# A change to a kernel

A Trainium2 kernel in raw Bass. Each change is traced through the code before it is run; then its result is given, and at the end why.

## The inputs

From the reference program:

~~~python
kernel_name = 'mk_flamingo_gated_d1_seqx_r8_4bc8f0'
~~~

The reference program's inputs, by name, type and shape:

~~~text
x: float32 [32, 64, 512]
ctx_4096: float32 [32, 64, 512]
g_xattn: float32 [1]
g_ffn: float32 [1]
L0_xattn_Wq: float32 [512, 64]
L0_xattn_Wk: float32 [512, 64]
L0_xattn_Wv: float32 [512, 64]
L0_xattn_Wo: float32 [64, 512]
L0_xattn_bo: float32 [64]
L0_xattn_g: float32 [1, 64, 1]
L0_ffn_gate_qweight: int32 [64, 1376]
L0_ffn_gate_scales: float16 [4, 1376]
L0_ffn_gate_zeros: int32 [4, 172]
L0_ffn_up_qweight: int32 [64, 1376]
L0_ffn_up_scales: float16 [4, 1376]
L0_ffn_up_zeros: int32 [4, 172]
L0_ffn_down_qweight: int32 [172, 512]
L0_ffn_down_scales: float16 [11, 512]
L0_ffn_down_zeros: int32 [11, 64]
~~~

## The kernel

This version passes the check below. Parts that the changes do not touch are left out, as marked.

~~~python
from contextlib import ExitStack
import concourse.bass as bass
from concourse import mybir
F32, F32R, BF16, F16, I32 = (mybir.dt.float32, mybir.dt.float32r, mybir.dt.bfloat16, mybir.dt.float16,
                             mybir.dt.int32)
ALU = mybir.AluOpType
ACT = mybir.ActivationFunctionType
AX = mybir.AxisListType
P = 128
BATCH, C, N = 32, 64, 512
HEADS, DH = 8, 64
O = HEADS * DH
OT = O // P
NT = N // P
PAIRS = BATCH // 2
EPS = 1e-5
INTER, GROUP, PACK = 1376, 128, 8
GH = N // GROUP
IT = (INTER + P - 1) // P
ROWS = BATCH * C
CHUNK = 512
CHUNKS = ROWS // CHUNK
TPC = CHUNK // P
# ... lines 24 to 29 stand in the diff
assert IT == DOWNS * (PAIRS // 2 - 2 - GH) + 3
ZW = 16
ZROWS = GH * INTER // PACK // ZW
ZWD = 22
# ... lines 34 to 53 stand in the diff
    count = [0]
    def tt(out, a, b, op):
        ins = pool.tensor_tensor(out, a, b, op)
        count[0] += 1
        if count[0] <= 7:
            ins.then_inc(step, 1)
            pool.wait_ge(step, before + count[0])
# ... lines 61 to 69 left out
def layer(nc, x, ctx, g_xattn, wq, wk, wv, wo, bo, g, matrices, g_ffn, out, xall, stats2, ident, w_gu, d_int,
          ek, ekT, xT_hi, xT_lo, scale_T):
    with ExitStack() as st:
        def sb(name, shape, dt=F32):
            return st.enter_context(nc.sbuf_tensor(name, shape, dt))
        def sem(name):
            return st.enter_context(nc.semaphore(name))
# ... lines 77 to 85 left out
        bo_col, gate_col, g_col, tanh_col, tanh_ffn = (
# ... lines 87 to 101 left out
        d_scale_T = sb("d_scale_T", [P, NJ, IT])
        with ExitStack() as attention_only:
            def at(name, shape, dt=F32):
                return attention_only.enter_context(nc.sbuf_tensor(name, shape, dt))
# ... lines 106 to 135 left out
            nibble = at("nibble", [P, 1], I32)
            zero_words = at("zero_words", [P, ZWD], I32)
            zero_ints = at("zero_ints", [P, ZWD, PACK], I32)
# ... lines 139 to 151 stand in the diff
        small = [st.enter_context(nc.psum_tensor(f"small{i}", [P, 512], F32)) for i in range(2)]
        k_pairs = [k_pair, act_pair]
        drain_ring = [k_pair[:, 0, :], k_pair[:, 1, :], act_pair[:, 0, :], act_pair[:, 1, :]]
        wq_ps, wk_ps, wo_ps = act_pair[:, 0, :], act_pair[:, 1, :], small[0][:, :]
        f_ps = [small[0][:, :], small[1][:, :]]
        z_bank = drain_ring
        gu_bank = [dve_pair[:, 0, :], dve_pair[:, 1, :], small[0][:, :]]
        wq_in, wk_in, wvo_in, small_in = (sem(n) for n in ("wq_in", "wk_in", "wvo_in", "small_in"))
        pool_consts, dve_consts = sem("pool_consts"), sem("dve_consts")
        weights_T, wT_ready, fold_mm, fold_ready = (sem(n) for n in ("weights_T", "wT_ready", "fold_mm", "fold_ready"))
        gate_parts = sem("gate_parts")
        wT_hi_ready, wT_lo_ready = sem("wT_hi_ready"), sem("wT_lo_ready")
        rden_step, norm_step, ss_bounded, bn2_done, yn_ready, rn_mm = (
            sem(n) for n in ("rden_step", "norm_step", "ss_bounded", "bn2_done", "yn_ready", "rn_mm"))
        loaded = [sem("loaded_even"), sem("loaded_odd")]
# ... lines 167 to 169 left out
        t_mm, k_mm, q_mm, kt_mm, b_mm = (sem(n) for n in ("t_mm", "k_mm", "q_mm", "kt_mm", "b_mm"))
        t_max, k_max, k_exp, kt_evac, q_exp, q_norm = (
            sem(n) for n in ("t_max", "k_max", "k_exp", "kt_evac", "q_exp", "q_norm"))
        d_mm, a_mm, m_mm, qmaxT_mm, ct_mm, f_mm, ss_mm = (
            sem(n) for n in ("d_mm", "a_mm", "m_mm", "qmaxT_mm", "ct_mm", "f_mm", "ss_mm"))
        d_evac, a_evac, m_evac, qmaxT_evac, ct_evac, y_evac, ss_evac = (
            sem(n) for n in ("d_evac", "a_evac", "m_evac", "qmaxT_evac", "ct_evac", "y_evac", "ss_evac"))
        kinv_ready, rden_ready, rn_ready, x1_done = (
            sem(n) for n in ("kinv_ready", "rden_ready", "rn_ready", "x1_done"))
        den_spread, rden_gathered, ss_spread, rn_gathered = (
            sem(n) for n in ("den_spread", "rden_gathered", "ss_spread", "rn_gathered"))
        scales_in, s_cast, sT_mm, sT_ready = sem("scales_in"), sem("s_cast"), sem("sT_mm"), sem("sT_ready")
        ln2_step, xn2_ready, xT_mm, xT_hi_ready, xT_lo_ready = (
            sem(n) for n in ("ln2_step", "xn2_ready", "xT_mm", "xT_hi_ready", "xT_lo_ready"))
        zeros_in, packed_in = sem("zeros_in"), sem("packed_in")
# ... lines 185 to 213 stand in the diff
        def half(b):
            return slice(b * C, (b + 1) * C)
        def masks_made(eng):
            eng.wait_ge(pool_consts, POOL_CONSTS)
            eng.wait_ge(dve_consts, DVE_CONSTS)
        def square_denominators(eng, grp):
            eng.dma_start(den_sq[32 * grp:32 * grp + 32, :],
                          den[32 * grp:32 * grp + 4, :].rearrange("h (k m) -> h k m", m=C)).then_inc(den_spread, 16)
        def gather_reciprocals(eng, b, part):
            rows = b * C + part * HEADS
            eng.dma_start(rden_rows[rows:rows + HEADS, :].bitcast(F32).rearrange("r (k m) -> r k m", m=C),
                          rden_parts[half(b), part, :].bitcast(F32)).then_inc(rden_gathered, 16)
        def load_weight_twice(eng, w, dst, done):
            for twice in range(2):
                eng.dma_start(dst[:, :, twice, :], w.rearrange("(t p) c -> p t c", p=P)).then_inc(done, 16)
        @block.sync
        def _(sp):
# ... lines 231 to 257 left out
            def load_weights(p, kind, k, count):
                qweight = matrices[kind][0]
                cols = qweight.shape[1]
                rows = width(k) if kind == 2 and isinstance(k, int) else P
# ... lines 262 to 272 left out
            def step(p, par, project, combine, residual, following=None, more=True):
                if combine:
                    r = p - 1
                    sp.wait_ge(d_evac, r + 1)
                    for grp in range(4 if project else 2):
                        square_denominators(sp, grp)
                    sp.wait_ge(rden_ready, r + 1)
                    for b in range(2 if project else 1):
                        for part in range(2):
                            gather_reciprocals(sp, b, part)
                if residual:
                    r2 = p - 2
                    sp.wait_ge(ss_evac, r2 + 1)
                    for b in range(2):
                        sp.dma_start(ss_sq[half(b), :],
                                     ss_rows[b::32, :].rearrange("q (k m) -> q k m", m=8)).then_inc(ss_spread, 16)
                if residual:
                    sp.wait_ge(rn_ready, 2 * r2 + 2)
                    for part in range(2):
                        sp.dma_start(rn_rows[2 * part:2 * part + 2, :].bitcast(F32).rearrange("b (k m) -> b k m", m=8),
                                     rn_parts[:, part, :].bitcast(F32)).then_inc(rn_gathered, 16)
                if project and more:
                    sp.wait_ge(ct_mm, p + 1)
                    load(p + 2, par)
                if following:
                    load_weights(p + 1, *following)
# ... lines 299 to 306 left out
            step(2 * GH + 1, 1, True, True, True, following=(2, 0, 2))
            with sp.Fori(GH + 1, PAIRS // 2 - 1) as i:
                step(2 * i, 0, True, True, True, following=(2, DOWNS * i - DOWNS * (GH + 1) + 2, 2))
                step(2 * i + 1, 1, True, True, True, following=(2, DOWNS * i - DOWNS * GH, 2))
            step(PAIRS - 2, 0, True, True, True, following=(2, IT - 1, 1), more=False)
            step(PAIRS - 1, 1, True, True, True, more=False)
            sp.wait_ge(w_int, PAIRS - 2)
# ... lines 314 to 319 stand in the diff
            with sp.Fori(0, PAIRS) as tile:
                sp.wait_ge(out_ready, tile + 1)
                sp.dma_start(out_rows[tile], xall[:, tile, :]).then_inc(stored, 16)
            sp.wait_ge(stored, 16 * PAIRS)
        @block.gpsimd
        def _(pool):
            made = [0]
            def then(ins):
                made[0] += 1
                ins.then_inc(pool_consts, 1)
# ... lines 330 to 352 left out
            def step(p, par, residual, following=True):
                if following:
                    ctx_low(p + 1, 1 - par)
                    if not (isinstance(p, int) and p == 0):
                        layernorm(p + 1)
                    x_low(p + 1, 1 - par)
                if residual:
                    inverse_norm(p - 2)
# ... lines 361 to 373 left out
            rows = head_of_row[:, :, :].rearrange("r t (e d) -> r t e d", e=2)
# ... lines 375 to 382 left out
            rows = batch_of_row[:, :].rearrange("r (b c) -> r b c", b=2)
# ... lines 384 to 401 left out
            def second_moments(part):
                first, count = ln2_parts[part]
                before, work = 11 * part, ln2_work[:, first:first + count, :]
                pool.wait_ge(bn2_done, first + count)
                moments(pool, stats2[:, first:first + count, :], work, inv_counts[:, :].unsqueeze(1).to_broadcast([P, count, 2]),
                        half_eps[:, :].unsqueeze(1).to_broadcast([P, count, 2]),
                        minus_half[:, 0:1].unsqueeze(1).to_broadcast([P, count, 1]), ln2_step, before).then_inc(ln2_step, 1)
                pool.wait_ge(ln2_step, before + 8)
                pool.tensor_scalar(work[..., 6:7], work[..., 7:8], XSCALE, None, ALU.mult).then_inc(ln2_step, 1)
                pool.wait_ge(ln2_step, before + 9)
                pool.tensor_tensor(work[..., 4:5], work[..., 0:1], work[..., 6:7], ALU.mult).then_inc(ln2_step, 1)
                pool.wait_ge(ln2_step, before + 10)
                pool.tensor_scalar(work[..., 5:6], work[..., 4:5], -1.0, None, ALU.mult).then_inc(ln2_step, 1)
                pool.wait_ge(ln2_step, before + 11)
            def ffn_normalised(k):
                if k >= 4:
# ... lines 418 to 438 stand in the diff
            step(PAIRS - 1, 1, True, False)
            pool.wait_ge(ct_mm, PAIRS)
            ffn_normalised(2)
            ffn_normalised(3)
            second_moments(1)
            ffn_normalised(4)
            ffn_normalised(5)
# ... lines 446 to 464 stand in the diff
        def _(act):
            load_weight_twice(act, wk, wk_sb, wk_in)
            load_weight_twice(act, wv, wv_sb, wvo_in)
            act.dma_start(wo_sb[:, :], wo).then_inc(wvo_in, 16)
            def ctx_high(p, i, par):
                act.wait_ge(loaded[par], 32 * (i + 1))
                act.activation(cs_hi[:, par, :], ctx_raw[:, par, :], ACT.Copy).then_inc(c_hi, 1)
            def x_high(p, par):
                act.wait_ge(xn_ready, p + 1)
                act.activation(xs_hi[:, par, :], xn[:, :], ACT.Copy).then_inc(x_hi, 1)
            ctx_high(0, 0, 0)
            act.wait_ge(weights_T, 1)
            act.activation(wqT_hi[:, :], wq_ps, ACT.Copy).then_inc(wT_hi_ready, 1)
            act.wait_ge(weights_T, 2)
            act.activation(wkT_hi[:, :], wk_ps, ACT.Copy, scale=-1.0).then_inc(wT_hi_ready, 1)
# ... lines 480 to 500 left out
            def step(p, i, par, project, combine, residual, last=False, drain=False):
                r = p - 1
                first = isinstance(p, int) and p == 0
                def k_exp_tile(t, b):
# ... lines 505 to 508 left out
                    act.activation(ek[:, b, t, :], k_pairs[t % 2][:, b, :], ACT.Exp, bias=kneg[:, b, t:t + 1],
                                   scale=-1.0, accum_out=ksum[:, k_slot(b, t):k_slot(b, t) + 1]).then_inc(k_exp, 1)
# ... lines 511 to 529 left out
                if drain and combine:
# ... lines 531 to 550 left out
                    act.activation(scale_T[:, 0:NJ, :], both[:, :, 0:2 * GH], ACT.Copy, scale=1.0 / XSCALE).then_inc(sT_ready, 1)
                    act.activation(d_scale_T[:, :, :], both[:, :, 2 * GH:], ACT.Copy).then_inc(sT_ready, 1)
                    act.activation(scale_T[:, NJ:IT - 1, :], rest[:, NJ:IT - 1, :], ACT.Copy,
                                   scale=1.0 / XSCALE).then_inc(sT_ready, 1)
                    last_w = width(IT - 1)
                    act.activation(scale_T[0:last_w, IT - 1, :], rest[0:last_w, IT - 1, :], ACT.Copy,
                                   scale=1.0 / XSCALE).then_inc(sT_ready, 1)
                    transposed(3)
# ... lines 559 to 567 stand in the diff
                if not last:
                    ctx_high(p + 1, i + par, 1 - par)
# ... lines 570 to 595 left out
                for t in range(NT):
# ... lines 597 to 600 left out
                    if t == 0:
                        act.wait_ge(ct_mm, p + 1)
                        act.activation(ctxT[:, :, :].rearrange("n t c -> n (t c)"), small[1][:, :],
                                       ACT.Copy).then_inc(ct_evac, 1)
            def transposed(k):
                act.wait_ge(xT_mm, k + 1)
                act.activation(xT_hi[:, :, k * P:(k + 1) * P], xT_bank(k).rearrange("k (g r) -> k g r", g=GH),
                               ACT.Copy).then_inc(xT_hi_ready, 1)
# ... lines 609 to 616 left out
            step(PAIRS - 1, PAIRS // 2 - 1, 1, True, True, True, last=True)
            step(PAIRS, PAIRS // 2, 0, False, True, True, drain=True)
# ... lines 619 to 661 stand in the diff
                act.wait_ge(xT_mm, k - 3)
# ... lines 663 to 696 stand in the diff
            pe.wait_ge(wq_in, 32)
            for t in range(OT):
                last = pe.transpose(wq_ps[:, t * P:(t + 1) * P], wq_sb[:, t, :, :].rearrange("p a c -> p (a c)"), ident[:, :])
# ... lines 700 to 708 left out
            def fold_weights():
                pe.wait_ge(wT_ready, 1)
                for h in range(HEADS):
                    rows = half(h % 2)
# ... lines 713 to 715 left out
            def scales_transposed():
                pe.wait_ge(s_cast, 2)
                for it in range(IT):
                    w = width(it)
                    rows = 2 * GH + (IT if it < NJ else 0)
                    first = it * (2 * GH + IT) if it < NJ else NJ * IT + it * 2 * GH
                    last = pe.transpose(drain_ring[3][0:w, first:first + rows], s_rows[0:rows, it * P:it * P + w],
                                        ident[0:rows, 0:rows])
                last.then_inc(sT_mm, 1)
            def ffn_input(k):
                if k == 3:
# ... lines 727 to 733 stand in the diff
                elif k >= 4:
                    pe.wait_ge(xT_lo_ready, k - 3)
                pe.wait_ge(xn2_ready, k + 1)
                for g in range(GH):
                    last = pe.transpose(xT_bank(k)[:, g * P:(g + 1) * P], xn2[k % 4][:, g * P:(g + 1) * P], ident[:, :])
                last.then_inc(xT_mm, 1)
            def last_output(t):
# ... lines 741 to 747 left out
                if t == OT - 1:
                    last.then_inc(f_mm, 1)
            def last_squared_norms():
                pe.wait_ge(y_evac, 2 * PAIRS)
                for q in range(4):
                    last = pe.matmul(small[1][32 * q:32 * q + 32, 0:P], batch_sum[:, :], ysq[:, q * P:(q + 1) * P],
                                     start=True, stop=True)
                last.then_inc(ss_mm, 1)
# ... lines 756 to 762 stand in the diff
            def step(p, i, par, project, combine, residual, drain=False):
                r = p - 1
# ... lines 765 to 1007 left out
                step(2 * i, i, 0, True, True, True)
                step(2 * i + 1, i, 1, True, True, True)
# ... lines 1010 to 1065 stand in the diff
                    ffn_input(5 + job // 2)
                if it == 0 and job == 4:
# ... lines 1068 to 1090 stand in the diff
        def _(dve):
            def layernorm_stats(p, i, par):
                dve.wait_ge(loaded[par], 32 * (i + 1))
                if not (isinstance(p, int) and p == 0):
                    dve.wait_ge(rstd_ready, p)
                dve.bn_stats(stats[:, :], xall[:, p, :]).then_inc(ln_stats, 1)
            def layernorm_apply(p):
# ... lines 1098 to 1100 left out
                dve.tensor_scalar(xn[:, :], xall[:, p, :], ln_work[:, 0:1], ln_work[:, 7:8], ALU.subtract,
                                  ALU.mult).then_inc(xn_ready, 1)
# ... lines 1103 to 1137 left out
            def less_zero(p, kind, k, count, part):
                rows, cols = weight_rows(kind, k), matrices[kind][0].shape[1]
# ... lines 1140 to 1152 left out
                ins = dve.tensor_tensor(out, packed[0:rows, piece].unsqueeze(1), zero[0:rows, piece].unsqueeze(1), ALU.subtract)
# ... lines 1154 to 1158 left out
            def normed_output(r2):
                dve.wait_ge(rn_mm, r2 + 1)
                dve.wait_ge(y_evac, 2 * (r2 + 1))
                bank = rn_bank(r2) if isinstance(r2, int) else small[0][:, :]
# ... lines 1163 to 1169 left out
            def ffn_low(k):
                cols = slice(k * P, (k + 1) * P)
                if k == 0:
                    dve.wait_ge(a_mm, PAIRS)
                dve.wait_ge(xT_hi_ready, k + 1)
                dve.tensor_tensor(xT_lo[:, :, cols], xT_bank(k).rearrange("k (g r) -> k g r", g=GH),
                                  xT_hi[:, :, cols], ALU.subtract).then_inc(xT_lo_ready, 1)
# ... lines 1177 to 1263 left out
            with dve.Fori(GH + 1, PAIRS // 2 - 1) as i:
                step(2 * i, i, 0, True, True, True, weights=(2, DOWNS * i - DOWNS * (GH + 1), 2))
                step(2 * i + 1, i, 1, True, True, True, weights=(2, DOWNS * i - DOWNS * (GH + 1) + 2, 2))
            step(PAIRS - 2, PAIRS // 2 - 1, 0, True, True, True, weights=(2, IT - 3, 2))
            step(PAIRS - 1, PAIRS // 2 - 1, 1, True, True, True, last=True, weights=(2, IT - 1, 1))
# ... lines 1269 to 1305 stand in the diff
                    ffn_low(4 + job // 2)
                if it == 0 and job == 5:
                    normed_output(PAIRS - 2)
                if it == 0 and job == 7:
                    attended(PAIRS - 2)
                if it == 1 and job == 7:
                    bound_norms(PAIRS - 1)
                if it == 3 and job == 4:
# ... lines 1314 to 1337 stand in the diff
        "L0_xattn_g", "L0_ffn_gate_qweight", "L0_ffn_gate_scales", "L0_ffn_gate_zeros", "L0_ffn_up_qweight",
        "L0_ffn_up_scales", "L0_ffn_up_zeros", "L0_ffn_down_qweight", "L0_ffn_down_scales", "L0_ffn_down_zeros"]
def build(nc, x, ctx, g_xattn, g_ffn, wq, wk, wv, wo, bo, g, gate_q, gate_s, gate_z, up_q, up_s, up_z, down_q, down_s,
          down_z, out):
    with ExitStack() as st:
        xall = st.enter_context(nc.sbuf_tensor("xall", [P, PAIRS, N], F32))
        stats2 = st.enter_context(nc.sbuf_tensor("stats2", [P, PAIRS, 6], F32))
        ident = st.enter_context(nc.sbuf_tensor("ident", [P, P], F32))
        w_gu = st.enter_context(nc.sbuf_tensor("w_gu", [P, 2, GH, INTER], BF16))
        d_int = st.enter_context(nc.sbuf_tensor("d_int", [P, IT, N], F32R))
        ek = st.enter_context(nc.sbuf_tensor("ek", [P, 2, OT, N], F32))
        ekT = st.enter_context(nc.sbuf_tensor("ekT", [P, NT, 2, O], F32))
        xT_hi, xT_lo = (t[:, :, :, :].rearrange("p a b c -> p (a b c)").bitcast(F16).rearrange("p (g r) -> p g r", g=GH)
                        for t in (ek, ekT))
        scale_T = st.enter_context(nc.sbuf_tensor("scale_T", [P, IT, 2 * GH], F32))
# ... lines 1353 to 1368 left out
~~~

## The check

Each version is built for the chip and then run in the instruction-level simulator with its race detector on. The run must end, and the outputs must be finite and agree with the reference within bounds. A version can fail by a data race, a semaphore race, a deadlock, NaN or inf, wrong values, a read of memory that it has not written, or a refusal by the build. The simulator fills memory that was never written with NaN and refuses most reads of bytes that still belong to an earlier tile. The race detector takes semaphore waits and drains, with what follows from them, as order. Queue order serves between TensorE's matmuls and transposes, except in the row-tile case below; on another engine it does not order a compute instruction's write after an earlier compute instruction's read, whatever the distance. It also counts as data races, when nothing orders them, two engines on one PSUM bank and 32-partition quadrant, reads included; two matmuls from different row tiles of one tiling mode into one bank and quadrant; and two Pool instructions in which different Q7 cores both read or both write the same 16 partitions, the cores being counted from each operand's start partition. A wait on an engine's compute instruction covers its earlier compute instructions. Most reads of SBUF or PSUM bytes last written under another tensor's name are refused, padding included.

## Change 1, to the kernel above

~~~diff
--- before.py
+++ after.py
@@ -24,6 +24,8 @@
 UNITS = IT * CHUNKS
 NJ = N // P
 XSCALE = 256.0
+LATE_UNITS = (1, 4, 5, 7, 8, 9, 11, 12)
+PLAIN = slice((NJ - 1) * P, NJ * P)
 HEAD_MASKS, POOL_CONSTS = 13, 25
 DVE_CONSTS = 6
 DOWNS = 4
@@ -34,20 +36,10 @@
 ZROWSD = IT * N // PACK // ZWD
 def width(it):
     return min(P, INTER - it * P)
-def on_vector(n, nt):
-    if n >= UNITS - 2:
-        return True
-    return nt == 0 and n % IT in (1, 2, 7, 8, 9, 10)
-def opened(n):
-    return n % IT == 0
-def sums_before(n, nt):
-    return ((m, s) for m in range(n + 1) for s in range(NJ) if m < n or s <= nt)
-def act_count(n, nt):
-    return sum(not on_vector(*u) for u in sums_before(n, nt))
-def dve_count(n, nt):
-    return sum(on_vector(*u) for u in sums_before(n, nt))
-def add_count(n, nt):
-    return sum(not on_vector(*u) and not opened(u[0]) for u in sums_before(n, nt))
+def adds_done(n, nt):
+    return 2 * (n - n // IT - 1) + nt + 1 if n % IT else 2 * (n - n // IT)
+def groups_done(n, job):
+    return 6 * n + job - (job > GH)
 def at_least(p, n):
     return not isinstance(p, int) or p >= n
 def moments(pool, stats, work, inv_counts, half_eps, minus_half, step, before):
@@ -139,13 +131,17 @@
             zero_plus = at("zero_plus", [P, ZWD * PACK], BF16)
         s_rows16 = zero[0:2 * GH + IT, 0:INTER].bitcast(F16)
         s_rows = packed[0:2 * GH + IT, :].bitcast(F32)
-        acc = sb("acc", [P, 3, 2, CHUNK])
+        acc = sb("acc", [P, 2, 2, CHUNK])
+        d_scale = sb("d_scale", [P, IT, P], F16)
         act_gate = sb("act_gate", [P, CHUNK])
         inter = sb("inter", [P, 2, CHUNK])
-        in_hi, in_lo = sb("in_hi", [P, 3, CHUNK], F32R), sb("in_lo", [P, 3, CHUNK], F32R)
-        y16 = sb("y16", [P, TPC, N], F16)
-        y_scaled = sb("y_scaled", [P, NJ, CHUNK])
-        yT = sb("yT", [P, 2, NJ, CHUNK])
+        in_hi, in_lo = sb("in_hi", [P, 2, CHUNK], F32R), sb("in_lo", [P, 2, CHUNK], F32R)
+        wd_hi, wd_lo = sb("wd_hi", [P, IT, P], F32R), sb("wd_lo", [P, IT, P], F32R)
+        ident16 = sb("ident16", [P, P], F16)
+        y_scaled = sb("y_scaled", [P, 2, CHUNK])
+        yT = sb("yT", [P, NJ - 1, CHUNK])
+        yT16 = sb("yT16", [P, NJ, CHUNK], F16)
+        wd = sb("wd", [P, IT, P])
         zeros_plus = [nc.dram_tensor(f"zeros_plus{m}", shape, BF16, kind="Internal").ap()
                       for m, shape in enumerate(((GH, INTER), (GH, INTER), (IT, N)))]
         dve_pair, k_pair, act_pair = (st.enter_context(nc.psum_tensor(f"pair{i}", [P, 2, 512], F32)) for i in range(3))
@@ -185,29 +181,34 @@
         nib, w_int = sem("nib"), sem("w_int")
         zwords_in, zints_ready, zplus_ready, zplus_out = (
             sem(n) for n in ("zwords_in", "zints_ready", "zplus_ready", "zplus_out"))
-        tanh_ready = sem("tanh_ready")
+        d_scale_in, tanh_ready = sem("d_scale_in"), sem("tanh_ready")
+        d_scaled, d_hi, d_lo, ident16_made = (sem(n) for n in ("d_scaled", "d_hi", "d_lo", "ident16_made"))
         gu_mm, s0_done, acc_done, gs_ready, inter_ready, in_hi_ready, in_lo_ready = (
             sem(n) for n in ("gu_mm", "s0_done", "acc_done", "gs_ready", "inter_ready", "in_hi_ready", "in_lo_ready"))
-        z_mm, z_act, z_dve, z_add, yT_mm = (sem(n) for n in ("z_mm", "z_act", "z_dve", "z_add", "yT_mm"))
-        y16_ready, out_ready, stored = sem("y16_ready"), sem("out_ready"), sem("stored")
+        z_mm, z_act, z_dve, z_add, y_plain, yT_mm = (
+            sem(n) for n in ("z_mm", "z_act", "z_dve", "z_add", "y_plain", "yT_mm"))
+        out_ready, stored = sem("out_ready"), sem("stored")
         ln2_parts = [(0, PAIRS - 4), (PAIRS - 4, 2), (PAIRS - 2, 1), (PAIRS - 1, 1)]
         def unpacked_in(p, kind):
             if kind < 2:
                 return 16 * (p - 1)
             return 16 * (2 * GH + 2 * (p - 1 - 2 * GH) - (1 if isinstance(p, int) and p == PAIRS - 1 else 0))
+        def late_input(n):
+            return LATE_UNITS.index(n) + 2 * TPC if n in LATE_UNITS else None
         def rn_bank(r2):
             return z_bank[0] if r2 == PAIRS - 2 else small[1 if r2 == PAIRS - 1 else 0][:, :]
         def xT_bank(k):
             return drain_ring[k % 4] if k < 2 * TPC else small[1][:, :]
-        def yT_bank(j, t):
-            return (gu_bank + [small[1][:, :]])[t] if j == CHUNKS - 1 else small[1][:, :]
+        def y_rows(j, t):
+            bank = gu_bank[t - 1] if j == CHUNKS - 1 and t else small[1][:, :]
+            return bank.bitcast(F16)[:, 0:N]
         def summed(eng, n, nt):
-            if on_vector(n, nt):
-                eng.wait_ge(z_dve, dve_count(n, nt))
-            elif opened(n):
-                eng.wait_ge(z_act, act_count(n, nt))
+            if nt == 2:
+                eng.wait_ge(z_dve, n + 1)
+            elif n % IT:
+                eng.wait_ge(z_add, adds_done(n, nt))
             else:
-                eng.wait_ge(z_add, add_count(n, nt))
+                eng.wait_ge(z_act, 2 * n + nt + 1)
         block = st.enter_context(nc.Block())
         x_rows = x.rearrange("(p two) c n -> p (two c) n", two=2)
         ctx_rows = ctx.rearrange("(p two) c n -> p (two c) n", two=2)
@@ -314,6 +315,7 @@
             for m in range(2):
                 sp.dma_start(s_rows16[m * GH:(m + 1) * GH, :], matrices[m][1]).then_inc(scales_in, 16)
             sp.dma_start(s_rows16[2 * GH:2 * GH + IT, 0:N], matrices[2][1]).then_inc(scales_in, 16)
+            sp.dma_start(d_scale[:, :, :], matrices[2][1][:, PLAIN].partition_broadcast(P)).then_inc(d_scale_in, 16)
             step(PAIRS, 0, False, True, True)
             step(PAIRS + 1, 1, False, False, True)
             out_rows = out.rearrange("(p two) c n -> p (two c) n", two=2)
@@ -418,21 +420,41 @@
                     pool.wait_ge(xT_mm, k - 3)
                 pool.tensor_scalar(xn2[k % 4], xall[:, k, :], ln2_work[:, k, 0:1], ln2_work[:, k, 6:7],
                                    ALU.subtract, ALU.mult).then_inc(xn2_ready, 1)
+            def plain_scaled():
+                pool.wait_ge(f_mm, PAIRS)
+                pool.wait_ge(w_int, PAIRS - 2)
+                pool.wait_ge(d_scale_in, 16)
+                for its in (slice(0, IT - 1), slice(IT - 1, IT)):
+                    rows = P if its.start == 0 else width(IT - 1)
+                    pool.tensor_tensor(wd[0:rows, its, :], d_int[0:rows, its, PLAIN].bitcast(F32),
+                                       d_scale[0:rows, its, :], ALU.mult).then_inc(d_scaled, 1)
+            def activated(n):
+                w = width(n % IT)
+                pool.wait_ge(gs_ready, n + 1)
+                pool.wait_ge(acc_done, 6 * n + 6)
+                if n >= 2:
+                    pool.wait_ge(in_hi_ready, n - 1)
+                    pool.wait_ge(in_lo_ready, n - 1)
+                pool.tensor_tensor(inter[0:w, n % 2, :], act_gate[0:w, :], acc[0:w, n % 2, 1, :],
+                                   ALU.mult).then_inc(inter_ready, 1)
             def low_part(n):
-                it = n % IT
-                w = width(it)
+                w = width(n % IT)
                 pool.wait_ge(in_hi_ready, n + 1)
-                if n >= 3:
-                    pool.wait_ge(z_mm, NJ * (n - 2))
-                pool.tensor_tensor(in_lo[0:w, n % 3, :], inter[0:w, n % 2, :], in_hi[0:w, n % 3, :].bitcast(F32),
+                if n >= 2:
+                    pool.wait_ge(z_mm, NJ * (n - 1))
+                pool.tensor_tensor(in_lo[0:w, n % 2, :], inter[0:w, n % 2, :], in_hi[0:w, n % 2, :].bitcast(F32),
                                    ALU.subtract).then_inc(in_lo_ready, 1)
             def add_sum(n, nt):
-                if n < 0 or on_vector(n, nt) or opened(n):
+                it = n % IT
+                if n < 0 or it == 0 or n == UNITS - 1:
                     return
-                total = yT[:, n // IT % 2, nt, :]
-                pool.wait_ge(z_act, act_count(n, nt))
+                total = yT[:, nt, :]
+                pool.wait_ge(z_act, 2 * n + nt + 1)
                 summed(pool, n - 1, nt)
-                pool.tensor_tensor(total, total, y_scaled[:, nt, :], ALU.add).then_inc(z_add, 1)
+                if it == IT - 1 and n >= IT:
+                    pool.wait_ge(yT_mm, TPC * (n // IT))
+                pool.tensor_tensor(yT16[:, nt, :] if it == IT - 1 else total, total, y_scaled[:, nt, :],
+                                   ALU.add).then_inc(z_add, 1)
             second_moments(0)
             ffn_normalised(0)
             ffn_normalised(1)
@@ -446,19 +468,23 @@
             ffn_normalised(6)
             step(PAIRS, 0, True, False)
             ffn_normalised(7)
+            plain_scaled()
             for n in range(UNITS):
-                add_sum(n - 3, 3)
+                if n:
+                    activated(n - 1)
+                add_sum(n - 3, 1)
                 if n:
                     low_part(n - 1)
                 if n == 1:
                     step(PAIRS + 1, 1, True, False)
+                if n == 2:
                     second_moments(2)
-                for nt in range(3):
-                    add_sum(n - 2, nt)
-                if n == 4:
+                if n == 5:
                     second_moments(3)
-            add_sum(UNITS - 3, 3)
-            low_part(UNITS - 1)
+                add_sum(n - 2, 0)
+            add_sum(UNITS - 3, 1)
+            add_sum(UNITS - 2, 0)
+            add_sum(UNITS - 2, 1)
         def k_slot(b, t):
             return b * OT + t
         @block.scalar
@@ -559,9 +585,6 @@
                     transposed(4)
                     return
                 if drain:
-                    transposed(5)
-                    transposed(6)
-                    transposed(7)
                     act.wait_ge(yn_ready, r - 1)
                     outputs()
                     return
@@ -619,43 +642,44 @@
             def open_sum(n, m):
                 it = n % IT
                 w = width(it)
-                act.wait_ge(gu_mm, 8 * n + m + 1)
-                if n >= 3:
-                    act.wait_ge(inter_ready, n - 2)
-                act.activation(acc[0:w, n % 3, m, :], gu_bank[m][0:w, :], ACT.Copy,
+                act.wait_ge(gu_mm, 8 * n + GH * m + 1)
+                if n >= 2 and m == 0:
+                    act.wait_ge(gs_ready, n - 1)
+                elif n >= 2:
+                    act.wait_ge(inter_ready, n - 1)
+                act.activation(acc[0:w, n % 2, m, :], gu_bank[(8 * n + GH * m) % 3][0:w, :], ACT.Copy,
                                scale=scale_T[0:w, it, 4 * m:4 * m + 1]).then_inc(s0_done, 1)
             def silu(n):
                 w = width(n % IT)
-                act.wait_ge(acc_done, 6 * n + 5)
+                act.wait_ge(acc_done, 6 * n + 3)
                 if n:
                     act.wait_ge(inter_ready, n)
-                act.activation(act_gate[0:w, :], acc[0:w, n % 3, 0, :], ACT.Silu).then_inc(gs_ready, 1)
+                act.activation(act_gate[0:w, :], acc[0:w, n % 2, 0, :], ACT.Silu).then_inc(gs_ready, 1)
             def high_part(n):
                 w = width(n % IT)
                 act.wait_ge(inter_ready, n + 1)
-                if n >= 3:
-                    act.wait_ge(z_mm, NJ * (n - 2))
-                act.activation(in_hi[0:w, n % 3, :], inter[0:w, n % 2, :], ACT.Copy).then_inc(in_hi_ready, 1)
+                if n >= 2:
+                    act.wait_ge(z_mm, NJ * (n - 2) + 1)
+                act.activation(in_hi[0:w, n % 2, :], inter[0:w, n % 2, :], ACT.Copy).then_inc(in_hi_ready, 1)
+            def plain_high():
+                for part, its in enumerate((slice(0, IT - 1), slice(IT - 1, IT))):
+                    rows = P if its.start == 0 else width(IT - 1)
+                    act.wait_ge(d_scaled, part + 1)
+                    act.activation(wd_hi[0:rows, its, :], wd[0:rows, its, :], ACT.Copy).then_inc(d_hi, 1)
             def scaled(n, nt):
-                if n < 0 or on_vector(n, nt):
+                if n < 0:
                     return
                 j, it = divmod(n, IT)
                 act.wait_ge(z_mm, NJ * n + nt + 1)
-                if opened(n):
-                    if j >= 2:
-                        act.wait_ge(yT_mm, TPC * (j - 1))
-                    target = yT[:, j % 2, nt, :]
-                else:
-                    used = [m for m in range(n) if not on_vector(m, nt) and not opened(m)]
-                    if used:
-                        act.wait_ge(z_add, add_count(used[-1], nt))
-                    target = y_scaled[:, nt, :]
-                act.activation(target, z_bank[nt], ACT.Copy, scale=d_scale_T[:, nt, it:it + 1]).then_inc(z_act, 1)
-            def half_precision(j, t):
-                act.wait_ge(yT_mm, TPC * j + t + 1)
+                if n:
+                    act.wait_ge(z_add, adds_done(n - 1, nt))
+                act.activation(y_scaled[:, nt, :] if it else yT[:, nt, :], z_bank[nt], ACT.Copy,
+                               scale=d_scale_T[:, nt, it:it + 1]).then_inc(z_act, 1)
+            def plain_sum(j):
+                act.wait_ge(z_mm, NJ * IT * (j + 1))
                 if j:
-                    act.wait_ge(out_ready, TPC * (j - 1) + t + 1)
-                act.activation(y16[:, t, :], yT_bank(j, t), ACT.Copy).then_inc(y16_ready, 1)
+                    act.wait_ge(yT_mm, TPC * j)
+                act.activation(yT16[:, NJ - 1, :], z_bank[NJ - 1], ACT.Copy).then_inc(y_plain, 1)
             def ffn_normalised(k):
                 part = [n for n, (start, _) in enumerate(ln2_parts) if k >= start][-1]
                 act.wait_ge(ln2_step, 11 * (part + 1))
@@ -663,34 +687,37 @@
                 act.activation(xn2[k % 4], xall[:, k, :], ACT.Identity, bias=ln2_work[:, k, 5:6],
                                scale=ln2_work[:, k, 6:7]).then_inc(xn2_ready, 1)
             for n in range(UNITS):
-                j, it = divmod(n, IT)
-                if n:
-                    silu(n - 1)
                 open_sum(n, 0)
-                open_sum(n, 1)
-                if n == 0:
-                    step(PAIRS + 1, PAIRS // 2, 1, False, False, True, drain=True)
-                    ffn_normalised(8)
-                    ffn_normalised(9)
+                if late_input(n - 1):
+                    transposed(late_input(n - 1))
                 if n == 1:
                     act.wait_ge(ss_mm, PAIRS)
                     act.activation(ss_rows[:, :], small[1][:, 0:P], ACT.Copy).then_inc(ss_evac, 1)
-                scaled(n - 2, 0)
                 if n:
                     high_part(n - 1)
+                else:
+                    transposed(5)
+                    transposed(6)
+                open_sum(n, 1)
+                scaled(n - 2, 0)
+                if n == 0:
+                    transposed(7)
+                silu(n)
+                if n == 0:
+                    act.activation(ident16[:, :], ident[:, :], ACT.Copy).then_inc(ident16_made, 1)
+                    step(PAIRS + 1, PAIRS // 2, 1, False, False, True, drain=True)
+                    plain_high()
+                    ffn_normalised(8)
+                    ffn_normalised(9)
                 scaled(n - 2, 1)
-                if 1 <= n <= 2 * TPC:
-                    transposed(2 * TPC - 1 + n)
-                if 1 <= n <= 2 * TPC - 2:
-                    ffn_normalised(2 * TPC + 1 + n)
-                if j and 3 <= it < 3 + TPC:
-                    half_precision(j - 1, it - 3)
-                scaled(n - 2, 2)
-                scaled(n - 2, 3)
-            silu(UNITS - 1)
+                if n > IT and n % IT == 1:
+                    plain_sum(n // IT - 1)
+                if late_input(n) and late_input(n) < PAIRS - 2:
+                    ffn_normalised(late_input(n) + 2)
             high_part(UNITS - 1)
-            for t in range(TPC):
-                half_precision(CHUNKS - 1, t)
+            scaled(UNITS - 2, 0)
+            scaled(UNITS - 2, 1)
+            plain_sum(CHUNKS - 1)
         @block.tensor
         def _(pe):
             pe.wait_ge(pool_consts, 2)
@@ -727,7 +754,7 @@
                     pe.wait_ge(sT_ready, 4)
                 elif k == 2 * TPC:
                     pe.wait_ge(ss_evac, PAIRS)
-                elif k == 2 * TPC + 2:
+                elif k == 2 * TPC + 1:
                     pe.wait_ge(yn_ready, PAIRS)
                 elif k > 2 * TPC:
                     pe.wait_ge(xT_lo_ready, k)
@@ -756,7 +783,7 @@
             def late_inverse_norm(r2):
                 pe.wait_ge(rn_gathered, 32 * (r2 + 1))
                 if r2 == PAIRS - 1:
-                    pe.wait_ge(xT_lo_ready, 2 * TPC + 2)
+                    pe.wait_ge(xT_lo_ready, 2 * TPC + 1)
                 else:
                     pe.wait_ge(xT_lo_ready, TPC + 1)
                 pe.matmul(rn_bank(r2), spread_batch[0:C, :], rn_rows[0:C, :], start=True, stop=True).then_inc(rn_mm, 1)
@@ -1010,56 +1037,70 @@
             step(PAIRS, PAIRS // 2, 0, False, True, True, drain=True)
             def gate_up(n, job):
                 j, it = divmod(n, IT)
-                w, (g, m) = width(it), divmod(job, 2)
+                w, (m, g) = width(it), divmod(job, GH)
                 if n == 0 and job == 0:
                     pe.wait_ge(w_int, PAIRS - 2)
-                    pe.wait_ge(xT_lo_ready, TPC)
-                if it == 0 and job == 0 and j:
-                    pe.wait_ge(xT_lo_ready, PAIRS)
-                if job >= 5:
-                    pe.wait_ge(acc_done, 6 * n + job - 4)
-                elif job >= 3:
-                    pe.wait_ge(s0_done, 2 * n + job - 2)
-                elif n:
-                    pe.wait_ge(acc_done, 6 * n + (-1, 0, -2)[job])
+                if it == 0 and job == 0:
+                    pe.wait_ge(xT_lo_ready, TPC * (j + 1))
+                count = 8 * n + job
+                if count >= 3:
+                    n_was, job_was = divmod(count - 3, 8)
+                    if job_was % GH == 0:
+                        pe.wait_ge(s0_done, 2 * n_was + job_was // GH + 1)
+                    else:
+                        pe.wait_ge(acc_done, groups_done(n_was, job_was))
                 lhsT = w_gu[:, m, g, it * P:it * P + w]
                 rows = slice(j * CHUNK, (j + 1) * CHUNK)
-                pe.matmul(gu_bank[job % 3][0:w, :], lhsT, xT_hi[:, g, rows], start=True, stop=False)
-                pe.matmul(gu_bank[job % 3][0:w, :], lhsT, xT_lo[:, g, rows], start=False, stop=True).then_inc(gu_mm, 1)
-            def down_product(n, k):
+                pe.matmul(gu_bank[count % 3][0:w, :], lhsT, xT_hi[:, g, rows], start=True, stop=False)
+                pe.matmul(gu_bank[count % 3][0:w, :], lhsT, xT_lo[:, g, rows], start=False, stop=True).then_inc(gu_mm, 1)
+            def high_product(n, nt):
+                j, it = divmod(n, IT)
+                w = width(it)
+                if nt == 0:
+                    pe.wait_ge(in_hi_ready, n + 1)
+                if n == 0 and nt == 0:
+                    pe.wait_ge(xT_lo_ready, 2 * TPC)
+                    pe.wait_ge(yn_ready, PAIRS - 1)
+                elif n and nt == 2:
+                    pe.wait_ge(z_dve, n)
+                elif n and nt < 2:
+                    pe.wait_ge(z_act, 2 * (n - 1) + nt + 1)
+                elif it == 0 and j:
+                    pe.wait_ge(y_plain, j)
+                if nt == NJ - 1:
+                    if n == 0:
+                        pe.wait_ge(d_lo, 2)
+                    pe.matmul(z_bank[nt], wd_hi[0:w, it, :], in_hi[0:w, n % 2, :], start=it == 0, stop=False)
+                    pe.matmul(z_bank[nt], wd_lo[0:w, it, :], in_hi[0:w, n % 2, :], start=False, stop=False)
+                else:
+                    pe.matmul(z_bank[nt], d_int[0:w, it, nt * P:(nt + 1) * P], in_hi[0:w, n % 2, :], start=True, stop=False)
+            def low_product(n, nt):
                 it = n % IT
-                w, (nt, low) = width(it), divmod(k, 2)
-                if low:
-                    if nt == 0:
-                        pe.wait_ge(in_lo_ready, n + 1)
+                w = width(it)
+                if nt == 0:
+                    pe.wait_ge(in_lo_ready, n + 1)
+                if nt == NJ - 1:
+                    pe.matmul(z_bank[nt], wd_hi[0:w, it, :], in_lo[0:w, n % 2, :], start=False,
+                              stop=it == IT - 1).then_inc(z_mm, 1)
                 else:
-                    if nt == 0:
-                        pe.wait_ge(in_hi_ready, n + 1)
-                    if n == 0:
-                        if nt == 0:
-                            pe.wait_ge(xT_lo_ready, 2 * TPC)
-                            pe.wait_ge(yn_ready, PAIRS - 1)
-                    elif on_vector(n - 1, nt):
-                        pe.wait_ge(z_dve, dve_count(n - 1, nt))
-                    else:
-                        pe.wait_ge(z_act, act_count(n - 1, nt))
-                ins = pe.matmul(z_bank[nt], d_int[0:w, it, nt * P:(nt + 1) * P], (in_hi, in_lo)[low][0:w, n % 3, :],
-                                start=not low, stop=bool(low))
-                if low:
-                    ins.then_inc(z_mm, 1)
+                    pe.matmul(z_bank[nt], d_int[0:w, it, nt * P:(nt + 1) * P], in_lo[0:w, n % 2, :], start=False,
+                              stop=True).then_inc(z_mm, 1)
             def rows_transposed(j, t):
-                for nt in range(NJ):
-                    if t == 0:
+                if t and j < CHUNKS - 1 or t == 0 and j:
+                    pe.wait_ge(out_ready, TPC * j + t)
+                elif t == 0:
+                    pe.wait_ge(ident16_made, 1)
+                    pe.wait_ge(xT_lo_ready, PAIRS)
+                if j == CHUNKS - 1 and t == 1:
+                    pe.wait_ge(acc_done, 6 * UNITS)
+                for nt in (0, 3, 2, 1):
+                    if t == 0 and nt == NJ - 1:
+                        pe.wait_ge(y_plain, j + 1)
+                    elif t == 0 and j == CHUNKS - 1:
+                        pe.wait_ge(z_dve, UNITS + (0, 2, 1)[nt])
+                    elif t == 0:
                         summed(pe, IT * j + IT - 1, nt)
-                if j == CHUNKS - 1:
-                    if t == 0:
-                        pe.wait_ge(acc_done, 6 * UNITS)
-                        pe.wait_ge(y16_ready, TPC * j)
-                elif t or j:
-                    pe.wait_ge(y16_ready, TPC * j + t)
-                for nt in range(NJ):
-                    last = pe.transpose(yT_bank(j, t)[:, nt * P:(nt + 1) * P], yT[:, j % 2, nt, t * P:(t + 1) * P],
-                                        ident[:, :])
+                    last = pe.transpose(y_rows(j, t)[:, nt * P:(nt + 1) * P], yT16[:, nt, t * P:(t + 1) * P], ident16[:, :])
                 last.then_inc(yT_mm, 1)
             def rest_of_attention(it, job):
                 if it == 0 and job in (1, 3, 5):
@@ -1068,23 +1109,30 @@
                     late_inverse_norm(PAIRS - 2)
                 if it == 1 and job == 2:
                     last_squared_norms()
-                if 1 <= it <= 2 * TPC and job == 5:
-                    ffn_input(2 * TPC - 1 + it)
+                if late_input(it) and job == 7:
+                    ffn_input(late_input(it))
                 if it == 3 and job == 1:
                     late_inverse_norm(PAIRS - 1)
             for n in range(UNITS):
                 j, it = divmod(n, IT)
                 for job in range(8):
                     gate_up(n, job)
-                    if n >= 2:
-                        down_product(n - 2, job)
-                    if j == 0:
-                        rest_of_attention(it, job)
-                    elif job == 1 and 3 <= it < 3 + TPC:
+                    if n >= 2 and job < NJ:
+                        high_product(n - 2, job)
+                    elif n >= 2:
+                        low_product(n - 2, job - NJ)
+                    if n <= LATE_UNITS[-1]:
+                        rest_of_attention(n, job)
+                    if j and job == 3 and 3 <= it < 3 + TPC:
                         rows_transposed(j - 1, it - 3)
-            for n in (UNITS - 2, UNITS - 1):
-                for k in range(8):
-                    down_product(n, k)
+            for nt in range(NJ):
+                high_product(UNITS - 2, nt)
+            for nt in range(NJ):
+                low_product(UNITS - 2, nt)
+            for nt in range(NJ):
+                high_product(UNITS - 1, nt)
+            for nt in range(NJ):
+                low_product(UNITS - 1, nt)
             for t in range(TPC):
                 rows_transposed(CHUNKS - 1, t)
         @block.vector
@@ -1269,37 +1317,55 @@
             step(PAIRS, PAIRS // 2, 0, False, True, True, drain=True)
             def add_group(n, job):
                 it = n % IT
-                w, (g, m) = width(it), divmod(job, 2)
+                w, (m, g) = width(it), divmod(job, GH)
                 dve.wait_ge(gu_mm, 8 * n + job + 1)
                 if g == 1:
                     dve.wait_ge(s0_done, 2 * n + m + 1)
                 else:
-                    dve.wait_ge(acc_done, 6 * n + job - 3)
-                dve.scalar_tensor_tensor(out=acc[0:w, n % 3, m, :], in0=gu_bank[job % 3][0:w, :],
-                                         scalar=scale_T[0:w, it, 4 * m + g:4 * m + g + 1], in1=acc[0:w, n % 3, m, :],
+                    dve.wait_ge(acc_done, groups_done(n, job) - 1)
+                dve.scalar_tensor_tensor(out=acc[0:w, n % 2, m, :], in0=gu_bank[(8 * n + job) % 3][0:w, :],
+                                         scalar=scale_T[0:w, it, 4 * m + g:4 * m + g + 1], in1=acc[0:w, n % 2, m, :],
                                          op0=ALU.mult, op1=ALU.add).then_inc(acc_done, 1)
-            def activated(n):
-                w = width(n % IT)
-                dve.wait_ge(gs_ready, n + 1)
-                dve.wait_ge(acc_done, 6 * n + 6)
-                if n >= 2:
-                    dve.wait_ge(in_lo_ready, n - 1)
-                dve.tensor_tensor(inter[0:w, n % 2, :], act_gate[0:w, :], acc[0:w, n % 3, 1, :],
+            def last_activated():
+                w = width(IT - 1)
+                dve.wait_ge(gs_ready, UNITS)
+                dve.wait_ge(acc_done, 6 * UNITS)
+                dve.wait_ge(in_lo_ready, UNITS - 2)
+                dve.tensor_tensor(inter[0:w, (UNITS - 1) % 2, :], act_gate[0:w, :], acc[0:w, (UNITS - 1) % 2, 1, :],
                                   ALU.mult).then_inc(inter_ready, 1)
+            def last_low_part():
+                n, w = UNITS - 1, width(IT - 1)
+                dve.wait_ge(in_hi_ready, n + 1)
+                dve.wait_ge(z_mm, NJ * (n - 1))
+                dve.tensor_tensor(in_lo[0:w, n % 2, :], inter[0:w, n % 2, :], in_hi[0:w, n % 2, :].bitcast(F32),
+                                  ALU.subtract).then_inc(in_lo_ready, 1)
+            def plain_low():
+                for part, its in enumerate((slice(0, IT - 1), slice(IT - 1, IT))):
+                    rows = P if its.start == 0 else width(IT - 1)
+                    dve.wait_ge(d_hi, part + 1)
+                    dve.tensor_tensor(wd_lo[0:rows, its, :], wd[0:rows, its, :],
+                                      wd_hi[0:rows, its, :].bitcast(F32), ALU.subtract).then_inc(d_lo, 1)
             def add_sum(n, nt):
-                if n < 0 or not on_vector(n, nt):
+                if n < 0:
                     return
                 j, it = divmod(n, IT)
-                total = yT[:, j % 2, nt, :]
+                total, scale = yT[:, nt, :], d_scale_T[:, nt, it:it + 1]
                 dve.wait_ge(z_mm, NJ * n + nt + 1)
+                if it == 0:
+                    if n:
+                        dve.wait_ge(z_dve, n)
+                    dve.tensor_scalar(total, z_bank[nt], scale, None, ALU.mult).then_inc(z_dve, 1)
+                    return
                 summed(dve, n - 1, nt)
-                dve.scalar_tensor_tensor(out=total, in0=z_bank[nt], scalar=d_scale_T[:, nt, it:it + 1], in1=total,
-                                         op0=ALU.mult, op1=ALU.add).then_inc(z_dve, 1)
+                if it == IT - 1 and j:
+                    dve.wait_ge(yT_mm, TPC * j)
+                dve.scalar_tensor_tensor(out=yT16[:, nt, :] if it == IT - 1 else total, in0=z_bank[nt], scalar=scale,
+                                         in1=total, op0=ALU.mult, op1=ALU.add).then_inc(z_dve, 1)
             def fed_forward(j, t):
                 tile = TPC * j + t
                 dve.wait_ge(tanh_ready, 1)
-                dve.wait_ge(y16_ready, tile + 1)
-                dve.scalar_tensor_tensor(out=xall[:, tile, :], in0=y16[:, t, :], scalar=tanh_ffn[:, 0:1],
+                dve.wait_ge(yT_mm, tile + 1)
+                dve.scalar_tensor_tensor(out=xall[:, tile, :], in0=y_rows(j, t), scalar=tanh_ffn[:, 0:1],
                                          in1=xall[:, tile, :], op0=ALU.mult, op1=ALU.add).then_inc(out_ready, 1)
             def rest_of_attention(it, job):
                 if it == 0 and job in (3, 5, 7):
@@ -1314,24 +1380,26 @@
                     normed_output(PAIRS - 1)
                 if it == 3 and job == 7:
                     attended(PAIRS - 1)
-                if 1 <= it <= 2 * TPC and job == 7:
-                    ffn_low(2 * TPC - 1 + it)
+                if late_input(it - 1) and job == 3:
+                    ffn_low(late_input(it - 1))
+                if it == 1 and job == 4:
+                    plain_low()
             for n in range(UNITS):
                 j, it = divmod(n, IT)
-                if n:
-                    activated(n - 1)
-                for job in range(2, 8):
-                    add_group(n, job)
-                    if job == 3:
-                        add_sum(n - 2, 0)
-                    if j == 0:
-                        rest_of_attention(it, job)
+                add_sum(n - 3, 2)
+                for job in range(8):
+                    if job % GH:
+                        add_group(n, job)
+                    if n <= LATE_UNITS[-1] + 1:
+                        rest_of_attention(n, job)
                 if j and 3 <= it < 3 + TPC:
                     fed_forward(j - 1, it - 3)
-            activated(UNITS - 1)
-            for n in (UNITS - 2, UNITS - 1):
-                for nt in range(NJ):
-                    add_sum(n, nt)
+            last_activated()
+            add_sum(UNITS - 3, 2)
+            add_sum(UNITS - 2, 2)
+            last_low_part()
+            for nt in (0, 2, 1):
+                add_sum(UNITS - 1, nt)
             for t in range(TPC):
                 fed_forward(CHUNKS - 1, t)
 _INS = ["x", "ctx_4096", "g_xattn", "g_ffn", "L0_xattn_Wq", "L0_xattn_Wk", "L0_xattn_Wv", "L0_xattn_Wo", "L0_xattn_bo",
~~~

### Trace

1. Hunks in order.
- Constants: adds `LATE_UNITS` and `PLAIN`; `adds_done` and `groups_done` replace the old counters.
- SBUF: `acc`, `in_hi`, `in_lo` go from 3 slots to 2. New: `d_scale`, `wd`, `wd_hi`, `wd_lo`, `ident16`, `yT16`. `y16` goes; `y_scaled` and `yT` shrink.
- Semaphores: `d_scale_in`, `d_scaled`, `d_hi`, `d_lo`, `ident16_made`, `y_plain`; `late_input` and `y_rows` are new, `summed` is redefined.
- Sync: one broadcast DMA into `d_scale`.
- Pool: `plain_scaled`, `activated`, new `low_part` and `add_sum` distances.
- ACT: `transposed(5..7)` move out of `step`, within unit 0; `plain_high`, `plain_sum`, reordered loop.
- PE: jobs become m-major, banks rotate over `count % 3`, high products precede low ones, column block 3 accumulates in PSUM, fp16 transposes.
- DVE: `plain_low`, `last_activated`, `last_low_part`, one sum per unit, `fed_forward` from PSUM.

2. Constants: IT=11, NJ=TPC=GH=4, CHUNKS=4, UNITS=44, PAIRS=16; last width 96. SBUF bytes per partition for the changed group: before 12288+12288+4096+8192+16384=53248; after 8192+2816+8192+11264+256+4096+6144+4096+5632=50688. Space falls.

3. Gate/up banks. `gate_up` waits for the reader of `count - 3`: for (0,3) it is (0,0), `s0_done` 1; for (0,4), `acc_done` 1; for (0,7) it is (0,4), `s0_done` 2; for (1,0) it is (0,5), `groups_done` = 4. Jobs 1,2,3,5,6,7 give 1..6, in DVE's order. ACT and DVE use the same `(8n+job) % 3`, so writer and readers agree.

4. Two `acc` slots. `open_sum(n,0)` waits `gs_ready` n-1, the silu of unit n-2; m=1 waits `inter_ready` n-1, the Pool product that read half 1. `silu(n)` waits `acc_done` 6n+3 and `inter_ready` n, protecting `act_gate`. No overwrite remains.

5. Two `in_hi` slots: is `z_mm` at `NJ * (n - 2) + 1` enough? All `in_hi` reads of unit n-2, the `wd_lo` matmul included, precede `low_product(n-2,0)` on PE, and the Trainium skill's TensorE page says matmuls complete in program order. Pool's own `in_hi` read in `low_part(n-2)` is behind `in_lo_ready` n-1, for which that low product waited. `low_part` waits `NJ*(n-1)`, the end of unit n-2. Both close.

6. Unit 0 as machine order. ACT: `open_sum(0,0)`, `transposed(5)`, `transposed(6)`, `open_sum(0,1)`, `transposed(7)`, `silu(0)`. PE: job 1 then input 5, job 3 then input 6, job 4 then `late_inverse_norm(14)`, job 5 then input 7. Job 4 needs only `acc_done` 1, job 5 `acc_done` 2. DVE at job 3 runs `ffn_low(5)`, needing `transposed(5)`, which follows PE job 1. Input 7 needs Pool's `ffn_normalised(7)`, after `inverse_norm(14)` and before `plain_scaled`. ACT then waits `yn_ready` 15, supplied by DVE at job 5. No cycle is visible.

7. `plain_scaled` waits `f_mm` 16, `w_int` 14 and `d_scale_in` 16. The printed `rest_of_attention` holds no output matmul, so `f_mm` 16 does not depend on the unit loop. `plain_high` follows, then DVE `plain_low` at unit 1 job 4, then PE `d_lo` 2 at unit 2. The last block has 96 rows in all three places (`plain_scaled`, `plain_high`, `plain_low`) and K=96 at use. No unwritten row is read.

8. Late inputs. Units 1,4,5,7,8,9,11,12 give k=8..15. Input 8 waits `ss_evac`; `rn_bank(15)` waits `xT_lo_ready` 9, met at DVE unit 2 job 3; input 9 waits `yn_ready` 16; from 10 on, `xT_lo_ready` k. `ffn_normalised` at units 1,4,5,7,8,9 makes 10..15 ahead of need; k=15 needs `second_moments(3)`, Pool unit 5. Chunk starts 11, 22, 33 need 8, 12, 16 low parts, all earlier. DVE's limit of unit 13 includes `ffn_low(15)`.

9. Steady state, unit n. Pool: `activated(n-1)`, `add_sum(n-3,1)`, `low_part(n-1)`, `add_sum(n-2,0)`. ACT: `high_part(n-1)`, `scaled(n-2,0)`, `silu(n)`, `scaled(n-2,1)`. `scaled(n-2,1)` needs `add_sum(n-3,1)`, already past in Pool's unit n. Adds come as (u,0),(u,1): `adds_done(10,0)`=19, `adds_done(11,·)`=20, `adds_done(42,1)`=78, which is 39 units times two. At n=11 `yT` is rewritten after 19 or 20, so the final add of unit 10 has read it.

10. Block 3 accumulation: `start=it == 0` in `z_bank[3]`, then no other matmul touches that bank until `y_plain`. At unit 12 job 7 `z_mm` reaches 44; ACT evacuates; PE opens the next group at unit 13 job 3 after `y_plain` 1. Other banks reopen only after `z_act` or `z_dve`. The has_written bits are never cleared mid-group.

11. fp16 transposes: 128 contiguous elements per piece, byte offsets 0,256,512,768, so pairs are aligned words, as the Trainium skill's PSUM page requires. Input, identity and output are all F16. `small[1]` is reused after `out_ready`; for chunk 3, t=1..3 take `gu_bank` after `acc_done` 264, which implies every `s0_done`. `yT16` is rewritten after `yT_mm` 4j by Pool, ACT and DVE alike.

12. Tail: do two engines raising `inter_ready` race? DVE's 44th follows `gs_ready` 44, and `silu(43)` waited `inter_ready` 43, Pool's last. For `in_lo_ready`, `last_low_part` comes after `add_sum(UNITS - 2, 2)`, which waits `z_mm` 171, and PE's `low_product(42,0)` had waited 43. `z_dve` ends 44, 45, 46 for nt 0, 2, 1, as `(0, 2, 1)[nt]` expects. `high_product(42,2)` needs `z_dve` 42, given after `last_activated`, which needs no later PE work.

13. Aliasing: `acc` and what follows are allocated after `attention_only` closes, so their bytes overlap attention tensors. `d_scale` lies 8192 bytes past the start of `acc`, and its DMA starts after `w_int` 14, before `step(PAIRS)`. Which tensor held those bytes, and its last reader, is in left-out lines. `wd` is behind `f_mm` 16 as well. The printed lines show no conflict.

14. Values: `d_scale` is the raw fp16 scale, as `d_scale_T` is; `wd_hi`/`wd_lo` keep the split, dropping only low times low. The fp16 rounding was already there in `y16`.

15. Nothing printed fails, so a pass is forecast. The riskiest new access is the early DMA write of `d_scale` into reused bytes, for which the closing line is `sp.wait_ge(w_int, PAIRS - 2)` only as far as shown; a data race there would be the first failure. Next is the shared `in_lo_ready`, closed by `add_sum(UNITS - 2, 2)` before `last_low_part()`.

Verdict before the run: it passes the check (chance of passing: 76 in 100).

### Result

The version passed the check. It also gave the right result on a Trainium2 chip.

## Why change 1 passed

A near version failed with a data race:

~~~text
PsumBankConflict: PSUM bank conflict (core 0): PE WRITE(small1) and the earlier DVE READ(small1) both use PSUM bank 7, partitions 0-31, and nothing orders them: the earlier instruction is DVE instruction #549 and engine PE is only synchronized with DVE instructions through #547.
[cut]
~~~

From that version to this one:

~~~diff
--- before.py
+++ after.py
@@ -201,6 +201,6 @@
             return drain_ring[k % 4] if k < 2 * TPC else small[1][:, :]
         def y_rows(j, t):
-            bank = dve_pair[:, 0, :] if j == CHUNKS - 1 and t >= 2 else small[1][:, :]
-            return bank.bitcast(F16)[:, (t % 2) * N:(t % 2 + 1) * N]
+            bank = gu_bank[t - 1] if j == CHUNKS - 1 and t else small[1][:, :]
+            return bank.bitcast(F16)[:, 0:N]
         def summed(eng, n, nt):
             if nt == 2:
@@ -1087,12 +1087,10 @@
                               stop=True).then_inc(z_mm, 1)
             def rows_transposed(j, t):
-                if t >= 2 and j < CHUNKS - 1:
-                    pe.wait_ge(out_ready, TPC * j + t - 1)
-                elif t == 0 and j:
-                    pe.wait_ge(out_ready, TPC * j)
+                if t and j < CHUNKS - 1 or t == 0 and j:
+                    pe.wait_ge(out_ready, TPC * j + t)
                 elif t == 0:
                     pe.wait_ge(ident16_made, 1)
                     pe.wait_ge(xT_lo_ready, PAIRS)
-                if j == CHUNKS - 1 and t == 2:
+                if j == CHUNKS - 1 and t == 1:
                     pe.wait_ge(acc_done, 6 * UNITS)
                 for nt in (0, 3, 2, 1):
@@ -1126,5 +1124,5 @@
                     if n <= LATE_UNITS[-1]:
                         rest_of_attention(n, job)
-                    if j and job == 1 and 3 <= it < 3 + TPC:
+                    if j and job == 3 and 3 <= it < 3 + TPC:
                         rows_transposed(j - 1, it - 3)
             for nt in range(NJ):
~~~

The fragile place is `small[1]`, where `rows_transposed` writes fp16 tiles and DVE's `fed_forward` now reads them straight from PSUM through `y_rows(j, t)`. For chunks 0 to 2 every tile lands in that one bank. `pe.wait_ge(out_ready, TPC * j + t)` holds tile t until DVE has finished all earlier tiles. In chunk 3, t=0 keeps that wait; t=1 to 3 move to `gu_bank[t - 1]`, three other banks, after `acc_done` 264.

The near version put odd and even tiles in two halves of one bank. Its t=1 met no `out_ready` wait, and its t=2 waited only for `TPC * j + t - 1`, which leaves the neighbouring tile's read unordered. The bytes were disjoint, but the bank was shared. The message names PE WRITE(small1) against DVE READ(small1), bank 7, partitions 0-31, with PE synchronized only through #547 and the read at #549. That read is likely a `fed_forward` of the tile before the one being written; the message does not print the tile.

The deciding rule is in the check and on the Trainium skill's PSUM page: two engines must be ordered by bank and quadrant, and disjoint columns do not help. On a chip the near version is not run; the page says such an overlap raises `PSUM_COLLISION`. The passing version also ran correctly on the chip.

The trace in hindsight. The forecast was right. Step 11 decided it: "`small[1]` is reused after `out_ready`", with chunk 3's t=1..3 in `gu_bank` after `acc_done` 264 (6 × 44). It states the bank reuse in one clause and does not count the wait per tile. Step 13 rested on left-out lines about which tensor held the bytes of `d_scale`; the pass settles that doubt for the simulator's race detector, and the correct chip result agrees. Step 6 relied on left-out lines for who raises `yn_ready`.

To carry over. When a change lets another engine read transposed tiles directly from PSUM, check that each new tile's write waits for the previous tile's read of the same bank, even where the two tiles use different halves of it.
